# A change to a kernel

A Trainium2 kernel in Tile for eight cores. Each change is traced through the code before it is run; then its result is given, and at the end why.

## The inputs

From the reference program:

~~~python
kernel_name = 'mk_adj_resnorm_d1_adj_r2_368dfd'
_drawn_inputs = setup_float32
def setup_float32(seed: int=0):
    np.random.seed(seed)
    _w = jnp.asarray
    def _rec_inputs():
        import jax
        import jax.numpy as jnp
        _gk = jax.random.key(0)
        x = -0.0005963 + 1.001 * jax.random.normal(jax.random.fold_in(_gk, 1), (2048, 256), jnp.float32)
        _a = jax.random.bernoulli(jax.random.fold_in(_gk, 2), 0.0078125, (2048, 2048))
        _a = jnp.logical_or(_a, jnp.swapaxes(_a, -1, -2))
        _a = jnp.logical_or(_a, jnp.eye(2048, dtype=bool))
        _af = _a.astype(jnp.float32)
        adj = _af
        return (x, adj)
    x, adj = _rec_inputs()
    def _L0_gnn_setup():
        import jax, jax.numpy as jnp
        import numpy as np
        N = 3072
        D_IN = 256
        D_OUT = 256
        DENSITY = 0.005
        key = jax.random.key(0)
        ks = jax.random.split(key, 12)
        x = jax.random.normal(ks[0], (N, D_IN), dtype=jnp.float32)
        adj_a = (jax.random.uniform(ks[1], (N, N)) < DENSITY).astype(jnp.float32)
        adj_b = (jax.random.uniform(ks[2], (N, N)) < DENSITY).astype(jnp.float32)
        W_sa = jax.random.normal(ks[3], (D_IN, D_OUT), dtype=jnp.float32) * (1.414 / np.sqrt(D_IN + D_OUT))
        a_sa = jax.random.normal(ks[4], (1, 2 * D_OUT), dtype=jnp.float32) * (1.414 / np.sqrt(1 + 2 * D_OUT))
        stdv = 1.0 / np.sqrt(D_OUT)
        W_gcnb = jax.random.uniform(ks[5], (D_IN, D_OUT), minval=-stdv, maxval=stdv, dtype=jnp.float32)
        b_gcnb = jax.random.uniform(ks[6], (D_OUT,), minval=-stdv, maxval=stdv, dtype=jnp.float32)
        s = 1.0 / np.sqrt(2 * D_IN)
        Wa = jax.random.uniform(ks[7], (1, 2 * D_IN), minval=-s, maxval=s, dtype=jnp.float32)
        ba = jax.random.uniform(ks[8], (1,), minval=-s, maxval=s, dtype=jnp.float32)
        Wb = jax.random.uniform(ks[9], (1, 2 * D_IN), minval=-s, maxval=s, dtype=jnp.float32)
        bb = jax.random.uniform(ks[10], (1,), minval=-s, maxval=s, dtype=jnp.float32)
        return {'x': x, 'adj_a': adj_a, 'adj_b': adj_b, 'W_sa': W_sa, 'a_sa': a_sa, 'W_gcnb': W_gcnb, 'b_gcnb': b_gcnb, 'Wa': Wa, 'ba': ba, 'Wb': Wb, 'bb': bb}
    _L0_gnn_all = _L0_gnn_setup()
    _L0_gnn_in = {k: v for k, v in _L0_gnn_all.items() if k in ('W_sa', 'a_sa', 'W_gcnb', 'b_gcnb', 'Wa', 'ba', 'Wb', 'bb')}
    del _L0_gnn_all
    return {'x': x, 'adj': adj, 'L0_gnn_W_sa': _L0_gnn_in['W_sa'], 'L0_gnn_a_sa': _L0_gnn_in['a_sa'], 'L0_gnn_W_gcnb': _L0_gnn_in['W_gcnb'], 'L0_gnn_b_gcnb': _L0_gnn_in['b_gcnb'], 'L0_gnn_Wa': _L0_gnn_in['Wa'], 'L0_gnn_ba': _L0_gnn_in['ba'], 'L0_gnn_Wb': _L0_gnn_in['Wb'], 'L0_gnn_bb': _L0_gnn_in['bb']}
def setup_float32(seed=0):
    import zlib
    import numpy as np
    out = dict(_drawn_inputs(seed))
    spreads = {}
    factors = {'L0_gnn_a_sa': 5.401, 'L0_gnn_b_gcnb': 8.0, 'L0_gnn_Wa': 4.394}
    for name, (base, spread) in spreads.items():
        noise = np.random.default_rng([zlib.crc32(name.encode()), seed]).standard_normal(out[name].shape)
        drawn = base * np.exp(spread * noise) if base else spread * noise
        out[name] = jnp.asarray(drawn.astype(out[name].dtype))
    for name, factor in factors.items():
        out[name] = (out[name] * factor).astype(out[name].dtype)
    return out
def setup_inputs():
    return {k: jnp.asarray(v).astype(jnp.bfloat16) for k, v in setup_float32(0).items()}
~~~

## The kernel

This version passes the check below.

~~~python
import math
import concourse.bass as bass
import concourse.tile as tile
from concourse import mybir
from concourse.libnrt import ArmIdentity
from concourse.masks import make_identity
from concourse.replica_groups import get_dma_mask_from_physical, logical_to_physical_core_id
BF = mybir.dt.bfloat16
F32 = mybir.dt.float32
ACT = mybir.ActivationFunctionType
ALU = mybir.AluOpType
AX = mybir.AxisListType
P = 128
N = 2048
D = 256
R = 256
NT = N // P
NODE = 128
NWARM = 10
def input_shard_spec():
    return {"adj": (("core_a", "core_b", "hbm"), None)}
def kernel(tc, ins, outs):
    nc = tc.nc
    x, adj = ins["x"], ins["adj"]
    W_sa, a_sa = ins["L0_gnn_W_sa"], ins["L0_gnn_a_sa"]
    W_g, b_g = ins["L0_gnn_W_gcnb"], ins["L0_gnn_b_gcnb"]
    Wa, ba, Wb, bb = (ins["L0_gnn_" + k] for k in ("Wa", "ba", "Wb", "bb"))
    out = outs[0]
    PE, V, S, G = nc.tensor, nc.vector, nc.scalar, nc.gpsimd
    def mm(o, l, r, start=False, stop=False):
        PE.matmul(o, lhsT=l, rhs=r, start=start, stop=stop, skip_group_check=True)
    with (
        tc.sbuf_pool(name="sb", bufs=1) as sb,
        tc.psum_pool(name="ps", bufs=1) as ps,
        tc.manual_schedule(),
    ):
        wsa = sb.tile([P, 2, D], BF, name="wsa")
        acol = sb.tile([P, 4], BF, name="acol")
        arow = sb.tile([1, 2 * D], BF, name="arow")
        xown = sb.tile([P, 2, D], BF, name="xown")
        x_sb = sb.tile([P, NT, D], BF, name="x_sb")
        adj_sb = sb.tile([P, 2, N], BF, name="adj_sb")
        wgx = sb.tile([P, 2, D + 2], BF, name="wgx")
        brow = sb.tile([P, D + 2], BF, name="brow")
        wc = sb.tile([P, 2, 4], BF, name="wc")
        wcol = sb.tile([P, 2, 4], BF, name="wcol")
        slp = sb.tile([P, 2, 2], BF, name="slp")
        ident = sb.tile([P, P], BF, name="ident")
        ones = sb.tile([P, R], BF, name="ones")
        mhalf = sb.tile([P, 2], F32, name="mhalf")
        lneps = sb.tile([P, 1], F32, name="lneps")
        every = [sb.tile([P, 7, D], BF, name=f"every{t}") for t in range(2)]
        mine = [sb.tile([P, D], BF, name=f"mine{t}") for t in range(2)]
        st = sb.tile([P, 2, 9], F32, name="st")
        junk = sb.tile([P, 1], F32, name="junk")
        sro = sb.tile([P, 2], F32, name="sro")
        srg = sb.tile([P, 8, 2], F32, name="srg")
        dhg = [sb.tile([P, 8, D + 2], BF, name=f"dhg{t}") for t in range(2)]
        def load_x(eng, lo, hi):
            eng.dma_start(out=x_sb[:, lo:hi, :], in_=x[P * lo : P * hi, :].rearrange("(t p) d -> p t d", p=P))
        def load_adj(eng, q):
            eng.dma_start(
                out=adj_sb[:, :, 512 * q : 512 * q + 512],
                in_=adj[:, 512 * q : 512 * q + 512].rearrange("(t p) j -> p t j", t=2),
            )
        nc.sync.dma_start(out=wsa[:], in_=W_sa.rearrange("(c p) d -> p c d", p=P))
        load_adj(nc.sync, 0)
        nc.sync.dma_start(out=arow[:], in_=a_sa[:, :])
        pid = S.partition_id()
        S.dma_start(out=xown[:], in_=x[bass.ds(pid * R, R), :].rearrange("(t p) d -> p t d", t=2))
        load_x(nc.sync, 0, 4)
        load_adj(nc.sync, 1)
        load_adj(nc.sync, 2)
        load_x(nc.sync, 4, 8)
        load_x(nc.sync, 8, 12)
        V.memset(ones[:], 1.0)
        V.memset(brow[:], 0.0)
        make_identity(nc, ident[:])
        G.memset(mhalf[:], -0.5)
        G.memset(lneps[:], math.log(1e-5))
        S.activation(junk[:], lneps[:], ACT.Exp)
        for t in range(2):
            V.memset(every[t][:], 0.0)
        V.memset(st[:, :, 6:8], 0.0)
        V.memset(st[:, :, 8:9], 4e-5 * D)
        pm = ps.tile([P, 512], F32, name="pm")
        psl = ps.tile([P, 512], F32, name="psl")
        pT = ps.tile([P, 2, R], F32, name="pT")
        pz = [ps.tile([P, 512], F32, name=f"pz{t}") for t in range(2)]
        def tr_tile(dt, name):
            return ps.tile([P, 1024 if dt == BF else 512], dt, name=name, tag="tr", bufs=3)
        adjT = sb.tile([P, NT, R], BF, name="adjT")
        e1 = sb.tile([P, NT, R], BF, name="e1")
        dm = sb.tile([P, NT, R], BF, name="dm")
        e2 = sb.tile([P, NT, R], BF, name="e2")
        down = sb.tile([P, 2], F32, name="down")
        dho = [sb.tile([P, D + 2], BF, name=f"dho{t}") for t in range(2)]
        xTo = sb.tile([P, 2, R], BF, name="xTo")
        eps = sb.tile([P, 2], F32, name="eps")
        wsaT = sb.tile([P, 2, D], BF, name="wsaT")
        Tb = sb.tile([P, 2, R], BF, name="Tb")
        gate = sb.tile([P, 2, 2], F32, name="gate")
        v1 = sb.tile([P, 2, D], F32, name="v1")
        rs = sb.tile([P, 2], F32, name="rs")
        iga = sb.tile([P, 2], F32, name="iga")
        x2 = sb.tile([P, 2, D], BF, name="x2")
        mv = sb.tile([P, 2, 2], F32, name="mv")
        rstd = sb.tile([P, 2], F32, name="rstd")
        z = [sb.tile([P, D], F32, name=f"z{t}") for t in range(2)]
        th = [sb.tile([P, D], BF, name=f"th{t}") for t in range(2)]
        y = [sb.tile([P, D], BF, name=f"y{t}") for t in range(2)]
        pas = {}
        def warm(n):
            for _ in range(n):
                mm(pz[1][:, 0:R], ones[:, 0:P], ones[:], start=True, stop=True)
        def nsr(j):
            return srg[:, j // 2, j % 2 : j % 2 + 1]
        def adj_transposes(q, lo=0, hi=4, into=None):
            dst = tr_tile(BF, f"pa{q}")[:] if into is None else into
            for u in range(lo, hi):
                pas[4 * q + u] = dst
                j = 4 * q + u
                for t in range(2):
                    PE.transpose(
                        dst[:, u * R + t * P : u * R + t * P + P], adj_sb[:, t, j * P : j * P + P], ident[:]
                    )
        def adj_evac(q, copy, lo=0, hi=4):
            copy(adjT[:, 4 * q + lo : 4 * q + hi, :].rearrange("p t i -> p (t i)"), pas[4 * q + lo][:, R * lo : R * hi])
        def t_mms(q, lo=0, hi=4):
            for j in range(4 * q + lo, 4 * q + hi):
                for c in range(2):
                    mm(pT[:, c, :], x_sb[:, j, c * P : c * P + P], adjT[:, j, :],
                       start=j == 0 and c == 0, stop=j == NT - 1)
        def p_mms(t, par, qs=range(4)):
            for j in (4 * q + 2 * u + par for q in qs for u in range(2)):
                mm(pz[0][:, 0 : D + 1], e2[:, j, 0:P], dhg[par][:, j // 2, 0 : D + 1], start=j == 0, stop=j == NT - 1)
        def p_last(par, lo):
            n = D // 2 + (lo > 0)
            for j in (4 * q + 2 * u + par for q in range(4) for u in range(2)):
                mm(pl[lo > 0][:, 0:n], e2[:, j, P:R], dhg[par][:, j // 2, lo : lo + n],
                   start=j == 0, stop=j == NT - 1)
        def exps(par, qs):
            for j in (4 * q + 2 * u + par for q in qs for u in range(2)):
                S.activation(e1[:, j, :], psl[:, 0:R], ACT.Exp, bias=nsr(j))
        def masks(q):
            js = slice(4 * q, 4 * q + 4)
            V.tensor_scalar(dm[:, js, :], adjT[:, js, :], 0.0, None, op0=ALU.not_equal)
        def mins(par, q):
            w = (slice(None), slice(4 * q + par, 4 * q + 4, 2), slice(None))
            V.tensor_tensor(e2[w], e1[w], dm[w], op=ALU.min)
        def own_rows(t):
            if t == 0:
                S.activation(dho[t][:, 0:D], pz[t][:, 0:D], ACT.Copy, scale=down[:, t : t + 1])
            else:
                V.tensor_scalar(dho[t][:, 0:D], pz[t][:, 0:D], down[:, t : t + 1], None, op0=ALU.mult)
            G.tensor_copy(dho[t][:, D : D + 2], down[:, t : t + 1].to_broadcast([P, 2]))
        def spread(t):
            return cc.remote_dma_broadcast_einops(
                dhg[t][:], dho[t][:], remote_sem=cc.sems[1 + t], repeat="R p f -> S p R f"
            )
        with tc.collective(replica_groups=[list(range(8))], shared_outs=[srg[:], dhg[0][:], dhg[1][:]], sems=3) as cc:
            for o, src in enumerate((ba, bb)):
                G.dma_start(out=brow[0:1, D + o : D + o + 1], in_=src.rearrange("(o d) -> o d", o=1))
            warm(NWARM)
            ptw = tr_tile(BF, "ptw")
            for dc in range(2):
                for kc in range(2):
                    PE.transpose(
                        ptw[:, dc * D + kc * P : dc * D + kc * P + P], wsa[:, kc, dc * P : dc * P + P], ident[:]
                    )
            V.tensor_copy(wsaT[:].rearrange("p a b -> p (a b)"), ptw[:, 0:512])
            adj_transposes(0, 0, 2)
            pac = pm[:, 8:12]
            for c in range(4):
                mm(pac[:, c : c + 1], arow[:, P * c : P * c + P], ones[0:1, 0:1], start=c == 0, stop=True)
            V.tensor_copy(acol[:], pac)
            adj_evac(0, S.copy, 0, 2)
            pxo = [tr_tile(BF, "pxo"), pz[0][:].bitcast(BF)]
            for kc in range(2):
                for t in range(2):
                    PE.transpose(pxo[kc][:, t * P : t * P + P], xown[:, t, kc * P : kc * P + P], ident[:])
            pw = pm[:, 16:20].rearrange("p (k s) -> p k s", k=2)
            for kc in range(2):
                for dc in range(2):
                    mm(pw[:, kc, :], wsaT[:, dc, kc * P : kc * P + P],
                       acol[:].rearrange("p (s c) -> p c s", s=2)[:, dc, :],
                       start=kc == 0 and dc == 0, stop=dc == 1)
            V.tensor_copy(xTo[:, 0, :], pxo[0][:, 0:R])
            V.tensor_scalar(wcol[:, :, 0:2], pw, -0.99, None, op0=ALU.mult)
            V.tensor_copy(xTo[:, 1, :], pxo[1][:, 0:R])
            V.scalar_tensor_tensor(
                wcol[:, :, 2:4], in0=pw, scalar=-0.99, in1=wcol[:, :, 0:2], op0=ALU.mult, op1=ALU.subtract
            )
            V.tensor_scalar(x2[:], xown[:], 2.0, None, op0=ALU.mult)
            adj_transposes(0, 2, 4, into=tr_tile(BF, "pa0b")[:])
            adj_evac(0, S.copy, 2, 4)
            t_mms(0, 0, 1)
            psc = pm[:, 32:36].rearrange("p (t s) -> p t s", t=2)
            for t in range(2):
                for k, (kc, v) in enumerate(((0, 0), (1, 0), (0, 2), (1, 2))):
                    mm(psc[:, t, :], xTo[:, kc, t * P : t * P + P], wcol[:, kc, v : v + 2],
                       start=t == 0 and k == 0, stop=k == 3)
            V.tensor_copy(sro[:], psc[:, :, 1])
            V.memset(adj_sb[:, 0, 1536:1537], 0.0)
            t_mms(0, 1, 2)
            inc = cc.remote_dma_broadcast_einops(srg[:], sro[:], remote_sem=cc.sems[0], repeat="R p f -> S p R f")
            load_adj(nc.sync, 3)
            load_x(nc.sync, 12, 16)
            with nc.allow_non_contiguous_dma(reason="small columns"):
                for g, w in enumerate((Wa, Wb)):
                    nc.sync.dma_start(out=wc[:, g, :], in_=w.rearrange("o (c p) -> p (o c)", p=P))
            nc.sync.dma_start(out=wgx[:, :, 0:D], in_=W_g.rearrange("(c p) d -> p c d", p=P))
            nc.sync.dma_start(out=brow[0:1, 0:D], in_=b_g.rearrange("(o d) -> o d", o=1))
            V.tensor_copy(slp[:, :, 0], psc[:, :, 0])
            V.tensor_tensor(slp[:, :, 1], psc[:, :, 0], slp[:, :, 0], op=ALU.subtract)
            S.activation(down[:], psc[:, :, 1], ACT.Exp, scale=0.01 / 0.99)
            for t in range(2):
                for kc in range(2):
                    mm(pz[t][:, 0:D], xTo[:, kc, t * P : t * P + P], wsa[:, kc, :], start=kc == 0, stop=kc == 1)
            own_rows(0)
            own_rows(1)
            inc0 = spread(0)
            adj_transposes(1)
            adj_evac(1, V.tensor_copy)
            for t in range(2):
                for v in range(2):
                    mm(psl[:, t * P : t * P + P], slp[:, t, v : v + 1].to_broadcast([P, P]), ident[:],
                       start=t == 0 and v == 0, stop=v == 1)
            S.activation(eps[:], psc[:, :, 0], ACT.Exp, bias=lneps[:], scale=-0.01 / 0.99)
            cc.wait_inc(cc.sems[0], inc, acquire=[srg[:]])
            exps(0, range(4))
            adj_transposes(2)
            adj_evac(2, V.tensor_copy)
            G.tensor_copy(junk[:], e1[:, 8, 0:1])
            incs = [inc0, spread(1)]
            G.tensor_copy(wgx[:, :, D : D + 2], wc[:, :, 0:2].rearrange("p g c -> p c g"))
            for t in range(2):
                cc.wait_inc(cc.sems[1 + t], incs[t], acquire=[dhg[t][:]])
        with tc.collective(replica_groups=[list(range(8))], shared_outs=[every[0][:], every[1][:]], sems=4) as cc:
            t_mms(0, 2, 4)
            t_mms(1)
            adj_transposes(3)
            t_mms(2)
            masks(0)
            masks(1)
            mins(0, 0)
            mins(0, 1)
            adj_evac(3, V.tensor_copy)
            t_mms(3)
            masks(2)
            mins(0, 2)
            masks(3)
            mins(0, 3)
            exps(1, range(4))
            V.tensor_copy(Tb[:].rearrange("p a b -> p (a b)"), pT[:].rearrange("p a b -> p (a b)"))
            for q in range(4):
                mins(1, q)
            pl = [tr_tile(F32, "pl"), pz[1]]
            sums = [pz[0][:, D : D + 1], pz[1][:, D // 2 : D // 2 + 1]]
            pv = [tr_tile(F32, f"pv{t}") for t in range(2)]
            def value_bias(t):
                mm(pv[t][:, 0 : D + 2], ones[:, 0:P], brow[:], start=True)
                for c in range(2):
                    mm(pv[t][:, D : D + 2], xTo[:, c, t * P : t * P + P], wc[:, :, 2 + c])
            def value_mms(t):
                for c in range(2):
                    mm(pv[t][:, 0 : D + 2], Tb[:, c, t * P : t * P + P], wgx[:, c, :], stop=c == 1)
            def gates(t):
                S.activation(gate[:, t, :], pv[t][:, D : D + 2], ACT.Tanh, scale=0.5)
                G.tensor_scalar(gate[:, t, :], gate[:, t, :], 1.0, 1e-20, op0=ALU.add, op1=ALU.max)
            def value_scale(t):
                S.activation(v1[:, t, :], pv[t][:, 0:D], ACT.Copy, scale=gate[:, t, 1:2])
            p_mms(0, 0)
            value_bias(0)
            value_bias(1)
            value_mms(0)
            value_mms(1)
            p_mms(0, 1)
            for lo in (D // 2, 0):
                for par in range(2):
                    p_last(par, lo)
            def row_scale(t):
                V.scalar_tensor_tensor(
                    rs[:, t : t + 1], in0=sums[t], scalar=eps[:, t : t + 1], in1=iga[:, t : t + 1],
                    op0=ALU.add, op1=ALU.mult,
                )
            def row_inv(t):
                V.reciprocal(rs[:, t : t + 1], rs[:, t : t + 1])
            def gated(t, lo, hi, src):
                V.scalar_tensor_tensor(
                    z[t][:, lo:hi], in0=src, scalar=rs[:, t : t + 1], in1=v1[:, t, lo:hi], op0=ALU.mult, op1=ALU.add
                )
            def squash(t):
                S.activation(th[t][:], z[t][:], ACT.Tanh, scale=0.25)
            def norm_y(t):
                V.tensor_tensor(y[t][:], th[t][:], x2[:, t, :], op=ALU.add)
            def norm_aggr(t):
                V.bn_aggr(mv[:, t, :], st[:, t, :])
                if t == 0:
                    G.tensor_tensor(rstd[:, 0:1], mv[:, 0, 1:2], mhalf[:, 0:1], op=ALU.pow)
                else:
                    S.activation(rstd[:, 1:2], mv[:, 1, 1:2], ACT.Abs_reciprocal_sqrt)
            def norm_out(t):
                (V if t else G).tensor_scalar(
                    mine[t][:], y[t][:], mv[:, t, 0:1], rstd[:, t : t + 1], op0=ALU.subtract, op1=ALU.mult
                )
            def send(t):
                for arm in tc.SwitchCoreId([mybir.EngineType.Pool], n=NODE):
                    rank = arm.logical % 8
                    base = arm.logical - rank
                    if rank == 0:
                        if t == 0:
                            cc.wait_entry_barrier(synchronizes=[every[0][:], every[1][:]])
                        incs = 0
                        for r in range(1, 8):
                            m = get_dma_mask_from_physical(logical_to_physical_core_id(base + r), arm.pa.phys)
                            incs += m.bit_count()
                        cc.wait_inc(cc.sems[t], incs, acquire=[every[t][:]])
                    else:
                        dst = ArmIdentity(logical_to_physical_core_id(base), n=NODE)
                        m = get_dma_mask_from_physical(arm.pa.phys, dst.pa.phys)
                        cc.remote_dma(
                            every[t][:, rank - 1, :], mine[t][:], remote_sem=cc.sems[t], local_sem=cc.sems[2 + t],
                            pid=dst.pa.pnc, routing_id=dst.pa.rid, dma_engine_mask=m,
                        )
            def sends_done():
                for arm in tc.SwitchCoreId([mybir.EngineType.Pool], n=NODE):
                    rank = arm.logical % 8
                    if rank:
                        dst = logical_to_physical_core_id(arm.logical - rank)
                        m = get_dma_mask_from_physical(arm.pa.phys, dst)
                        for t in range(2):
                            cc.wait_inc(cc.sems[2 + t], m.bit_count(), acquire_for_writing=[mine[t][:]])
            for t in range(2):
                gates(t)
            value_scale(0)
            value_scale(1)
            V.reciprocal(iga[:], gate[:, :, 0])
            row_scale(0)
            row_inv(0)
            gated(0, 0, D, pz[0][:, 0:D])
            squash(0)
            row_scale(1)
            row_inv(1)
            norm_y(0)
            gated(1, D // 2, D, pl[1][:, 0 : D // 2])
            V.bn_stats(st[:, 0, 0:6], y[0][:])
            norm_aggr(0)
            gated(1, 0, D // 2, pl[0][:, 0 : D // 2])
            squash(1)
            norm_out(0)
            send(0)
            norm_y(1)
            V.bn_stats(st[:, 1, 0:6], y[1][:])
            norm_aggr(1)
            norm_out(1)
            send(1)
            sent = G.memset(junk[:], 0.0)
            sends_done()
        oview = out.rearrange("(r t p) d -> t p r d", t=2, p=P)
        for t in range(2):
            nc.sync.dma_start(out=oview[t, :, 0, :], in_=mine[t][:])
        stores = [nc.sync.dma_start(out=oview[t, :, 1:8, :], in_=every[t][:]) for t in range(2)]
        tc.add_manual_dep(stores[0].ins, sent.ins.name,
            mybir.DependencyInfo(mybir.DependencyClass.Sync, mybir.DependencyReason.DATA), reason="sends first")
~~~

## The check

Each version is built for the chip and then run in the instruction-level simulator with its race detector on. The run must end, and the outputs must be finite and agree with the reference within bounds. A version can fail by a data race, a semaphore race, a deadlock, NaN or inf, wrong values, a read of memory that it has not written, or a refusal by the build. The simulator fills memory that was never written with NaN and refuses most reads of bytes that still belong to an earlier tile. Tile gives a tile its slot at its first write; tiles of one tag take their slots in the order in which the code first writes them, while other ready work may be reordered; a deadlock over slots is found when the kernel is built.

## Change 1, to the kernel above

~~~diff
--- before.py
+++ after.py
@@ -53,6 +53,7 @@
         mine = [sb.tile([P, D], BF, name=f"mine{t}") for t in range(2)]
         st = sb.tile([P, 2, 9], F32, name="st")
         junk = sb.tile([P, 1], F32, name="junk")
+        junk2 = sb.tile([P, 1], F32, name="junk2")
         sro = sb.tile([P, 2], F32, name="sro")
         srg = sb.tile([P, 8, 2], F32, name="srg")
         dhg = [sb.tile([P, 8, D + 2], BF, name=f"dhg{t}") for t in range(2)]
@@ -101,8 +102,8 @@
         Tb = sb.tile([P, 2, R], BF, name="Tb")
         gate = sb.tile([P, 2, 2], F32, name="gate")
         v1 = sb.tile([P, 2, D], F32, name="v1")
+        iga = sb.tile([P, 2], F32, name="iga")
         rs = sb.tile([P, 2], F32, name="rs")
-        iga = sb.tile([P, 2], F32, name="iga")
         x2 = sb.tile([P, 2, D], BF, name="x2")
         mv = sb.tile([P, 2, 2], F32, name="mv")
         rstd = sb.tile([P, 2], F32, name="rstd")
@@ -131,13 +132,10 @@
                 for c in range(2):
                     mm(pT[:, c, :], x_sb[:, j, c * P : c * P + P], adjT[:, j, :],
                        start=j == 0 and c == 0, stop=j == NT - 1)
-        def p_mms(t, par, qs=range(4)):
+        def p_mms(t, par, lo, qs=range(4)):
+            n = D // 2 + (lo > 0)
             for j in (4 * q + 2 * u + par for q in qs for u in range(2)):
-                mm(pz[0][:, 0 : D + 1], e2[:, j, 0:P], dhg[par][:, j // 2, 0 : D + 1], start=j == 0, stop=j == NT - 1)
-        def p_last(par, lo):
-            n = D // 2 + (lo > 0)
-            for j in (4 * q + 2 * u + par for q in range(4) for u in range(2)):
-                mm(pl[lo > 0][:, 0:n], e2[:, j, P:R], dhg[par][:, j // 2, lo : lo + n],
+                mm(pzh[t][lo > 0][:, 0:n], e2[:, j, t * P : t * P + P], dhg[par][:, j // 2, lo : lo + n],
                    start=j == 0, stop=j == NT - 1)
         def exps(par, qs):
             for j in (4 * q + 2 * u + par for q in qs for u in range(2)):
@@ -145,8 +143,8 @@
         def masks(q):
             js = slice(4 * q, 4 * q + 4)
             V.tensor_scalar(dm[:, js, :], adjT[:, js, :], 0.0, None, op0=ALU.not_equal)
-        def mins(par, q):
-            w = (slice(None), slice(4 * q + par, 4 * q + 4, 2), slice(None))
+        def mins(par, q, lo=0, hi=R):
+            w = (slice(None), slice(4 * q + par, 4 * q + 4, 2), slice(lo, hi))
             V.tensor_tensor(e2[w], e1[w], dm[w], op=ALU.min)
         def own_rows(t):
             if t == 0:
@@ -253,10 +251,12 @@
             mins(0, 3)
             exps(1, range(4))
             V.tensor_copy(Tb[:].rearrange("p a b -> p (a b)"), pT[:].rearrange("p a b -> p (a b)"))
-            for q in range(4):
+            for q in range(2):
                 mins(1, q)
-            pl = [tr_tile(F32, "pl"), pz[1]]
-            sums = [pz[0][:, D : D + 1], pz[1][:, D // 2 : D // 2 + 1]]
+            for q in range(2, 4):
+                mins(1, q, 0, P)
+            pzh = [[pm, pz[0]], [tr_tile(F32, "pl"), pz[1]]]
+            sums = [pz[t][:, D // 2 : D // 2 + 1] for t in range(2)]
             pv = [tr_tile(F32, f"pv{t}") for t in range(2)]
             def value_bias(t):
                 mm(pv[t][:, 0 : D + 2], ones[:, 0:P], brow[:], start=True)
@@ -270,15 +270,19 @@
                 G.tensor_scalar(gate[:, t, :], gate[:, t, :], 1.0, 1e-20, op0=ALU.add, op1=ALU.max)
             def value_scale(t):
                 S.activation(v1[:, t, :], pv[t][:, 0:D], ACT.Copy, scale=gate[:, t, 1:2])
-            p_mms(0, 0)
-            value_bias(0)
-            value_bias(1)
-            value_mms(0)
-            value_mms(1)
-            p_mms(0, 1)
+            for q in range(4):
+                for lo in (D // 2, 0):
+                    p_mms(0, 0, lo, (q,))
+            for t in range(2):
+                value_bias(t)
+            for t in range(2):
+                value_mms(t)
             for lo in (D // 2, 0):
-                for par in range(2):
-                    p_last(par, lo)
+                p_mms(0, 1, lo)
+            def seen(t):
+                V.tensor_copy(junk2[:], v1[:, t, 0:1])
+            def gate_inv(t):
+                V.reciprocal(iga[:, t : t + 1], gate[:, t, 0:1])
             def row_scale(t):
                 V.scalar_tensor_tensor(
                     rs[:, t : t + 1], in0=sums[t], scalar=eps[:, t : t + 1], in1=iga[:, t : t + 1],
@@ -286,12 +290,13 @@
                 )
             def row_inv(t):
                 V.reciprocal(rs[:, t : t + 1], rs[:, t : t + 1])
-            def gated(t, lo, hi, src):
+            def gated(t, lo):
                 V.scalar_tensor_tensor(
-                    z[t][:, lo:hi], in0=src, scalar=rs[:, t : t + 1], in1=v1[:, t, lo:hi], op0=ALU.mult, op1=ALU.add
+                    z[t][:, lo : lo + D // 2], in0=pzh[t][lo > 0][:, 0 : D // 2], scalar=rs[:, t : t + 1],
+                    in1=v1[:, t, lo : lo + D // 2], op0=ALU.mult, op1=ALU.add,
                 )
-            def squash(t):
-                S.activation(th[t][:], z[t][:], ACT.Tanh, scale=0.25)
+            def squash(t, lo):
+                S.activation(th[t][:, lo : lo + D // 2], z[t][:, lo : lo + D // 2], ACT.Tanh, scale=0.25)
             def norm_y(t):
                 V.tensor_tensor(y[t][:], th[t][:], x2[:, t, :], op=ALU.add)
             def norm_aggr(t):
@@ -301,7 +306,7 @@
                 else:
                     S.activation(rstd[:, 1:2], mv[:, 1, 1:2], ACT.Abs_reciprocal_sqrt)
             def norm_out(t):
-                (V if t else G).tensor_scalar(
+                V.tensor_scalar(
                     mine[t][:], y[t][:], mv[:, t, 0:1], rstd[:, t : t + 1], op0=ALU.subtract, op1=ALU.mult
                 )
             def send(t):
@@ -331,23 +336,36 @@
                         m = get_dma_mask_from_physical(arm.pa.phys, dst)
                         for t in range(2):
                             cc.wait_inc(cc.sems[2 + t], m.bit_count(), acquire_for_writing=[mine[t][:]])
-            for t in range(2):
-                gates(t)
+            for src in (sro, dho[0], dho[1]):
+                G.memset(src[:, 0:1], 0.0)
+            gates(0)
             value_scale(0)
+            gates(1)
             value_scale(1)
-            V.reciprocal(iga[:], gate[:, :, 0])
+            mins(1, 2, P, R)
+            gate_inv(0)
+            mins(1, 3, P, R)
+            for lo in (D // 2, 0):
+                for par in range(2):
+                    p_mms(1, par, lo)
             row_scale(0)
+            gate_inv(1)
             row_inv(0)
-            gated(0, 0, D, pz[0][:, 0:D])
-            squash(0)
+            seen(0)
+            gated(0, D // 2)
+            squash(0, D // 2)
+            gated(0, 0)
+            squash(0, 0)
+            seen(1)
+            norm_y(0)
             row_scale(1)
+            V.bn_stats(st[:, 0, 0:6], y[0][:])
             row_inv(1)
-            norm_y(0)
-            gated(1, D // 2, D, pl[1][:, 0 : D // 2])
-            V.bn_stats(st[:, 0, 0:6], y[0][:])
             norm_aggr(0)
-            gated(1, 0, D // 2, pl[0][:, 0 : D // 2])
-            squash(1)
+            gated(1, D // 2)
+            squash(1, D // 2)
+            gated(1, 0)
+            squash(1, 0)
             norm_out(0)
             send(0)
             norm_y(1)
~~~

### Trace

1. Inventory, in diff order.
- `junk2`: new SBUF `[P,1]` F32.
- `iga` and `rs` swap declaration order.
- `p_mms(t, par, lo, qs)` replaces both the old `p_mms` and `p_last`, and writes `pzh[t][lo > 0]`.
- `mins` gains a column range.
- `mins(1, 2)` and `mins(1, 3)` are split at column P. `pzh = [[pm, pz[0]], [pl, pz[1]]]` is new, and `sums` moves to column 128.
- The `p_mms` calls are reissued per quarter and half. `seen` and `gate_inv` are new.
- `gated` and `squash` work on halves.
- `norm_out(0)` moves from Pool to Vector.
- Three Pool memsets are added on `sro`, `dho[0]`, `dho[1]`, and the tail is reordered.

2. Declarations. Swapping two tiles, each written in full before its reads, changes addresses only. `p_last` and the name `pl` have no remaining use: `gated` now goes through `pzh`, and both are called only after `pzh` exists.

3. Shapes in `p_mms`.
- `lo = 128`: n = 129, rhs `dhg[par][:, j // 2, 128:257]`. `dhg` is 258 wide, and column 256 holds the row factor written through `dho[t][:, D : D + 2]`. The output is `pz[t][:, 0:129]`, so the sum is at column 128, which is what `sums` reads.
- `lo = 0`: n = 128, rhs columns 0 to 127, output in `pm` or `pl`.
- The lhsT is `e2[:, j, t*P : t*P+P]`: 0:128 for t = 0, 128:256 for t = 1.
- `gated(t, 128)` reads `pz[t][:, 0:128]` and `gated(t, 0)` reads the other bank. The halves match.

4. Accumulation flags.
- t = 0, par 0, q = 0, lo = 128: j = 0 starts in `pz[0]`, then j = 2. Next lo = 0: j = 0 starts in `pm`, then j = 2.
- q = 1 gives j = 4, 6; q = 3 gives 12, 14. None of these starts.
- par 1 runs j = 1, 3, ..., 15 and stops at 15.
- t = 1: for each lo, par 0 begins with j = 0, then par 1 ends at 15.
- Could one start clear another open group? By the Trainium skill's PSUM page, `first_mm` clears the bits of a whole bank over the quadrants written. The four groups sit in four banks, and the interleaved `pz[0]` and `pm` groups never share one. Each group has sixteen products and one start.

5. Is `pm` still live when it is reused? It held `pac`, `pw` and `psc`. The last readers of `psc` are `V.tensor_copy(sro...)`, the two `slp` operations, `down`, and `S.activation(eps[:], psc[:, :, 0], ...)`, all written earlier in the first collective. Same-tile tracking makes the PE write wait for those Scalar and Vector reads, bank conflict included. No later line reads `pm` as `psc`.

6. `pz[0]` and `pz[1]`. Earlier contents were the `warm` products, `pxo[1]`, and the own-row products read by `own_rows`. Those reads precede in the code and are tracked. Nothing later expects the old full-width layout.

7. Tag `tr`, 3 buffers. First writes in order: ptw, pa0, pxo, pa0b, pa1, pa2, pa3, pv0, pv1, pl. Slots rotate 0,1,2,0,1,2,0, then pv0 in 1 after pa1, pv1 in 2 after pa2, pl in 0 after pa3. The evacuations `adj_evac(1)`, `(2)` and `(3)` all precede on Vector. `pl` does not wait for `pv`. Total banks: pm, psl, pT, two pz, three tr, which is 8.

8. Is every byte of `e2` written before its read? For par 1, q = 0 and 1 are full width. For q = 2, columns 0:128 of j = 9, 11 come from `mins(1, 2, 0, P)`, and q = 3 gives 13, 15. `p_mms(0, 1, lo)` reads only 0:128. Columns 128:256 come from `mins(1, 2, P, R)` and `mins(1, 3, P, R)`, both written before `p_mms(1, par, lo)`. Their inputs `e1` and `dm` were finished by `exps(1, ...)` and `masks`. A late Vector write beside a PE read touches disjoint columns.

9. Can the engines block each other? Vector runs `mins(1,2,P,R)`, `gate_inv(0)`, `mins(1,3,P,R)`. `gate_inv(0)` needs Pool, which needs Scalar's tanh, which needs `value_mms(0)`. PE issues that before `p_mms(0, 1)` and before `p_mms(1, ...)`. PE then waits for the last `mins`. The chain runs one way, so there is no cycle.

10. The vector tail. `gate_inv(0)` precedes `row_scale(0)`; `gate_inv(1)` precedes `row_scale(1)`. Each `row_scale` has one PSUM input plus SBUF operands, which is legal. `seen(t)` copies `v1[:, t, 0:1]`, written by `value_scale(t)`. Both halves of `z[t]` and `th[t]` are written before `norm_y(t)`. `bn_stats` for t = 0 follows `norm_y(0)`, with `row_scale(1)` between.

11. `norm_out(0)` on Vector reads `mv` (Vector) and `rstd[:, 0:1]` (Pool's pow), a tracked cross-engine wait. `send(0)` on Pool now takes `mine[0]` from Vector, just as `send(1)` takes `mine[1]`. Pool no longer owns the producer, but the `remote_dma` names `mine[t][:]` as its source, so the dependency is visible.

12. Pool memsets on `sro`, `dho[0]`, `dho[1]`: can they overwrite data still being sent? These tiles are the sources of the three `remote_dma_broadcast_einops` calls. `cc.wait_inc(cc.sems[...])` counts arrivals here, and does not prove that this core's outgoing reads have ended. The broadcasts pass no `local_sem`, while `send` passes one and `sends_done` waits for it with `acquire_for_writing`. With none passed, the source read is an ordinary tile access of a traced instruction, and a later write gets a write-after-read wait. The memsets then act as that wait. The printed lines do not show how the local completion is tracked, so this remains the open risk.

13. Do the memsets spoil values or stall for ever? `sro` and `dho` have no later reader; the matmuls read `dhg`. The Pool wait needs only DMAs already issued in the first collective, with no dependence on a later Pool instruction or on a peer's second phase. Operands are F32 and BF16 SBUF columns, legal for Pool.

14. Weighing. Indices, accumulation groups, banks, slots and operand placement close. The riskiest new access is `G.memset(src[:, 0:1], 0.0)` over broadcast sources. It is closed by Tile's dependency on the broadcast's read of `sro[:]` and `dho[t][:]`, given that no `local_sem` takes over that bookkeeping. Were it untracked, a data race would come first. The forecast is a pass.

Verdict before the run: it passes the check (chance of passing: 81 in 100).

### Result

The version passed the check.

## Why change 1 passed

A near version read memory that it had not written, or went out of bounds:

~~~text
concourse.bass_interp.WorkerFailure: Worker process crashed during simulation: 1 (exit code 1), 3 (exit code 1), 6 (exit code 1), 7 (exit code 1), 8 (exit code 1)
Worker 1 raised RuntimeError: Attempt to read data for sbuf tensor e2_160 (id: 35) accessed memory that's uninitialized
(The other workers' errors are in this exception's `raised`, and on stderr.)
~~~

From that version to this one:

~~~diff
--- before.py
+++ after.py
@@ -280,7 +280,4 @@
             for lo in (D // 2, 0):
                 p_mms(0, 1, lo)
-            for lo in (D // 2, 0):
-                for par in range(2):
-                    p_mms(1, par, lo)
             def seen(t):
                 V.tensor_copy(junk2[:], v1[:, t, 0:1])
@@ -349,4 +346,7 @@
             gate_inv(0)
             mins(1, 3, P, R)
+            for lo in (D // 2, 0):
+                for par in range(2):
+                    p_mms(1, par, lo)
             row_scale(0)
             gate_inv(1)
~~~

The riskiest place is the split of the odd-tile minima. `mins(1, 2, 0, P)` and `mins(1, 3, 0, P)` now fill only columns 0 to 127 of `e2` for j = 9, 11, 13 and 15. Columns 128 to 255 of those four tiles are filled later by `mins(1, 2, P, R)` and `mins(1, 3, P, R)`. `p_mms(1, par, lo)` reads exactly those columns through `e2[:, j, t * P : t * P + P]`.

The passing version writes that loop after `mins(1, 3, P, R)`, so each read has a writer earlier in the code, and Tile makes the matmuls wait for Vector. `p_mms(0, 1, lo)`, which stays ahead, reads only columns 0 to 127.

The near version has the same loop straight after `p_mms(0, 1, lo)`, ahead of both late minima. A read that precedes its write in the code gets no dependency on it; at most the later write waits for the read. The message names `e2_160` as uninitialized. Likely the reads are the par = 1 products from j = 9 on; the message gives no instruction. The two versions differ only in the place of this loop.

The deciding rule is Tile's code-order dependency tracking, applied to the printed lines; the message confirms the unwritten read.

On a chip. No chip run of this version is shown, and a pass in the simulator leaves that open.

The trace in hindsight. The forecast was right. Step 8 decided it: it names the four tiles j = 9, 11, 13, 15, both column halves, and the late minima "both written before `p_mms(1, par, lo)`". The near version breaks exactly that order.

Step 7 holds: "pa0, pxo, pa0b, pa1, pa2, pa3, pv0, pv1, pl". In the code the first write to `pl` is in `p_mms(1, par, lo)` at lo = 0, after both `value_bias` calls, so that order holds; its slots recount as pa1 in 1, pa2 in 2, pa3 in 0, and the stated result stands. Step 2 is false in one detail, "each written in full before its reads": `row_scale(0)` reads column 0 of `iga` before `gate_inv(1)` writes column 1, and `row_inv(0)` reads column 0 of `rs` before `row_scale(1)` writes column 1. Each column is written before its own read, so the step's conclusion stands. 

Step 12 rested on a guess about how the broadcasts' source reads are tracked; the pass settles that the simulator's detector accepts the three Pool memsets.

To carry over. When a change splits a producer by columns and delays one part, check for each consumer that the delayed part is written earlier in the code than the read, tile by tile and column by column.
